# Rework of the score path: batch-to-partition layout, the layer 3 matmuls, the score transpose and PSUM bank use, the score bias, and the order of startup loads and vector steps

A Trainium2 kernel in raw Bass, reviewed for correctness before it was run.

## The reference

~~~python
import numpy as np
import jax
import jax.numpy as jnp
def _softmax(x, axis=-1):
    return jax.nn.softmax(x, axis=axis)
def _gelu(x):
    return jax.nn.gelu(x, approximate=True)
def _silu(x):
    return jax.nn.silu(x)
def _sigmoid(x):
    return jax.nn.sigmoid(x)
def _layernorm(x, axis=-1, eps=1e-05):
    m = jnp.mean(x, axis=axis, keepdims=True)
    v = jnp.var(x, axis=axis, keepdims=True)
    return (x - m) / jnp.sqrt(v + eps)
def _scatter_add(tgt, idx, src, axis=0):
    return tgt.at[idx].add(src)
def _segment_sum(src, seg, n):
    return jax.ops.segment_sum(src, seg, n)
kernel_name = 'mk_rec_standalone_d1_rec_r8_ede5ce'
def setup_inputs(seed: int=0):
    np.random.seed(seed)
    _w = jnp.asarray
    def _rec_inputs():
        import jax
        import jax.numpy as jnp
        _rk = jax.random.key(seed)
        r_mask = jax.random.randint(jax.random.fold_in(_rk, 1), (512, 200), 0, 2, jnp.int32)
        return r_mask
    r_mask = _rec_inputs()
    def _L0_rec_setup():
        import jax, jax.numpy as jnp
        import numpy as np
        B, S, D = (512, 200, 64)
        POS_DIM = 2
        H1, H2 = (80, 40)
        NEG_INF = -1000000000.0
        key = jax.random.key(seed)
        ks = jax.random.split(key, 12)
        scale = lambda fan_in: 1.0 / np.sqrt(fan_in)
        return {'sequence_emb': jax.random.normal(ks[0], (B, S, D), dtype=jnp.float32), 'target_emb': jax.random.normal(ks[1], (B, D), dtype=jnp.float32), 'mask': jax.random.randint(ks[2], (B, S), 0, 2, dtype=jnp.int32), 'pos_emb': jax.random.normal(ks[3], (S, POS_DIM), dtype=jnp.float32) * 0.02, 'proj_w': jax.random.normal(ks[4], (D + POS_DIM, D), dtype=jnp.float32) * scale(D + POS_DIM), 'proj_b': jnp.zeros((D,), dtype=jnp.float32), 'w1': jax.random.normal(ks[5], (4 * D, H1), dtype=jnp.float32) * scale(4 * D), 'b1': jnp.zeros((H1,), dtype=jnp.float32), 'w2': jax.random.normal(ks[6], (H1, H2), dtype=jnp.float32) * scale(H1), 'b2': jnp.zeros((H2,), dtype=jnp.float32), 'w3': jax.random.normal(ks[7], (H2, 1), dtype=jnp.float32) * scale(H2), 'b3': jnp.zeros((1,), dtype=jnp.float32)}
    _L0_rec_all = _L0_rec_setup()
    _L0_rec_in = {k: v for k, v in _L0_rec_all.items() if k in ('sequence_emb', 'target_emb', 'pos_emb', 'proj_w', 'proj_b', 'w1', 'b1', 'w2', 'b2', 'w3', 'b3')}
    del _L0_rec_all
    return {'r_mask': r_mask, 'L0_rec_sequence_emb': _L0_rec_in['sequence_emb'], 'L0_rec_target_emb': _L0_rec_in['target_emb'], 'L0_rec_pos_emb': _L0_rec_in['pos_emb'], 'L0_rec_proj_w': _L0_rec_in['proj_w'], 'L0_rec_proj_b': _L0_rec_in['proj_b'], 'L0_rec_w1': _L0_rec_in['w1'], 'L0_rec_b1': _L0_rec_in['b1'], 'L0_rec_w2': _L0_rec_in['w2'], 'L0_rec_b2': _L0_rec_in['b2'], 'L0_rec_w3': _L0_rec_in['w3'], 'L0_rec_b3': _L0_rec_in['b3']}
def reference(r_mask, L0_rec_sequence_emb, L0_rec_target_emb, L0_rec_pos_emb, L0_rec_proj_w, L0_rec_proj_b, L0_rec_w1, L0_rec_b1, L0_rec_w2, L0_rec_b2, L0_rec_w3, L0_rec_b3):
    import jax
    import jax.numpy as jnp
    def _L0_rec_ref(sequence_emb, target_emb, mask, pos_emb, proj_w, proj_b, w1, b1, w2, b2, w3, b3):
        import jax, jax.numpy as jnp
        import numpy as np
        B, S, D = (512, 200, 64)
        POS_DIM = 2
        H1, H2 = (80, 40)
        NEG_INF = -1000000000.0
        tgt = jnp.broadcast_to(target_emb[:, None, :], (B, S, D))
        pos = jnp.broadcast_to(pos_emb[None, :, :], (B, S, POS_DIM))
        tgt = jnp.concatenate([tgt, pos], axis=-1) @ proj_w + proj_b
        din = jnp.concatenate([tgt, sequence_emb, tgt - sequence_emb, tgt * sequence_emb], axis=-1)
        h = jax.nn.sigmoid(din @ w1 + b1)
        h = jax.nn.sigmoid(h @ w2 + b2)
        score = (h @ w3 + b3)[..., 0]
        score = jnp.where(mask == 0, jnp.float32(NEG_INF), score)
        attn = jax.nn.softmax(score, axis=-1)
        return jnp.einsum('bs,bsd->bd', attn, sequence_emb)
    y = _L0_rec_ref(L0_rec_sequence_emb, L0_rec_target_emb, r_mask, L0_rec_pos_emb, L0_rec_proj_w, L0_rec_proj_b, L0_rec_w1, L0_rec_b1, L0_rec_w2, L0_rec_b2, L0_rec_w3, L0_rec_b3)
    return y
_drawn_inputs = setup_inputs
def setup_inputs(seed=0):
    import zlib
    import numpy as np
    out = dict(_drawn_inputs(seed))
    spreads = {'L0_rec_proj_b': (0.0, 2.0), 'L0_rec_b1': (0.0, 2.0), 'L0_rec_b2': (0.0, 2.0)}
    factors = {'L0_rec_pos_emb': 64.0}
    for name, (base, spread) in spreads.items():
        noise = np.random.default_rng([zlib.crc32(name.encode()), seed]).standard_normal(out[name].shape)
        drawn = base * np.exp(spread * noise) if base else spread * noise
        out[name] = jnp.asarray(drawn.astype(out[name].dtype))
    for name, factor in factors.items():
        out[name] = (out[name] * factor).astype(out[name].dtype)
    return out
~~~

## The kernel before

This version passed the check below.

Parts that the change does not touch are left out, as marked.

~~~python
import concourse.bass as bass
from concourse import mybir
from contextlib import ExitStack
def din_attention_program(nc, r_mask, seq, target, pos_emb, proj_w, proj_b, w1, b1, w2, b2, w3, b3, out):
    fp32 = mybir.dt.float32
    i32 = mybir.dt.int32
    ALU = mybir.AluOpType
    ACT = mybir.ActivationFunctionType
    AX = mybir.AxisListType
    B, S, D = seq.shape
    H1, H2 = w2.shape
    POS = pos_emb.shape[1]
    P = 128
    Q = B // P
    NP = S // 2
    NQ = S // 4
    NGRP = S // 8
    BLK = 16
    NBLK = -(-S // BLK)
    TILE = 32
    NT = P // TILE
    PPT = BLK // 2 // NT
    SQ = B // TILE
    HALF = 64
    HB = H1 - HALF
    SHARED = NBLK - 3
    KEPT = {SHARED: 2, SHARED + 1: 1, SHARED + 2: 0}
    NEG_INF = -1000000000.0
    LOWEST = -3.0e38
    NX, NZA, NZB, NG, NE, RING, SQRING = 8, 4, 2, 12, 3, 2, 4
    def steps_of(c):
        return min(BLK, S - c * BLK)
    def pairs_of(c):
        return steps_of(c) // 2
    def last_pair(c):
        return (c * BLK + steps_of(c)) // 2 - 1
    def block_of_last_group(g):
        c = g * 8 // BLK
        return c if 0 <= g < NGRP and 4 * g + 3 == last_pair(c) else None
    L2_LAG, L3_LAG, ST_LAG = 1, 2, 3
    seq_v = seq.rearrange("(q p) s d -> p q s d", p=P)
    seq_sq = seq.rearrange("(r k) (m i) (h d) -> i h r k m d", r=TILE, i=2, h=2)
    mask_v = r_mask.rearrange("(q p) s -> p q s", p=P)
    tgt_v = target.rearrange("(q p) d -> p q d", p=P)
    out_v = out.rearrange("(q p) d -> p q d", p=P)
    ctx = ExitStack()
    with ctx:
        ctx.enter_context(nc.allow_non_contiguous_dma(reason="squares of 32 features, small vectors, the position table"))
        def sb(name, shape, dt=fp32):
            return ctx.enter_context(nc.sbuf_tensor(name, shape, dt))
        def ps(name, n=512):
            return ctx.enter_context(nc.psum_tensor(name, [P, n], fp32))
        def sem(name):
            return ctx.enter_context(nc.semaphore(name))
# ... lines 55 to 81 left out
        UA = sb("UA", [P, 512])
        UB = sb("UB", [P, 512])
        b1_2 = sb("b1_2", [P, 2])
        VA = sb("VA", [P, S])
        VB = sb("VB", [P, NGRP])
# ... lines 87 to 93 left out
        bias3 = sb("bias3", [P, 1])
        X1 = [sb(f"X1_{r}", [P, 4, 512]) for r in range(NX // 4)]
        X2 = [sb(f"X2_{r}", [P, 512]) for r in range(NX)]
        HidA = [sb(f"HidA{r}", [P, 2, 512]) for r in range(NZA)]
        HidB = [sb(f"HidB{r}", [P, 512]) for r in range(NZB)]
        G = [sb(f"G{r}", [P, 512]) for r in range(NG)]
        rows = [sb(f"rows{r}", [P, 512]) for r in range(2)]
        masked = [sb(f"masked{r}", [P, Q, BLK + 1]) for r in range(2)]
        shifted = [sb(f"shifted{r}", [P, Q, BLK + 1]) for r in range(2)]
        E = [sb(f"E{r}", [P, Q, BLK + 1]) for r in range(NE)]
        mix = sb("mix", [P, Q, BLK, D + 1])
        mix_v = [sb("mix_v0", [P, 3 * D * BLK]), sb("mix_v1", [P, 2 * D * BLK])]
        acc = sb("acc", [P, Q, D + 1])
        inv = sb("inv", [P, Q, 1])
        result = sb("result", [P, Q, D])
        pA = ps("pA", 1024)
        pB = ps("pB")
        pT = ps("pT")
        pL2 = [ps(f"pL2{i}") for i in range(4)]
        def bank3(c):
            return {NBLK - 2: pA[:, 512:1024], NBLK - 1: pL2[0]}.get(c, pB)
        def bank_st(c):
            return {NBLK - 2: pA[:, 512:1024], NBLK - 1: pL2[1]}.get(c, pL2[0])
        sums = {NBLK - 2: pL2[2], NBLK - 1: pL2[3]}
        crossed = {NBLK - 2: pT, NBLK - 1: pL2[0]}
        s_seq = [sem(f"seq_loaded{r}") for r in range(RING)]
        s_sq = [sem(f"squares_loaded{r}") for r in range(SQRING)]
        s_first = [sem(f"first_quads_loaded{u}") for u in range(4)]
        s_tgt = sem("target_loaded")
# ... lines 123 to 140 left out
        s_zb = sem("targets_added_last_units")
        s_ha = sem("hidden1_first_units_done")
        s_hb = sem("hidden1_last_units_done")
        s_l2 = sem("layer2_done")
        s_g = sem("hidden2_done")
        s_l3 = sem("layer3_done")
        s_rows = sem("rows_copied")
        s_st = sem("scores_transposed")
        s_fill = sem("scores_preset")
        s_soft = sem("softmax_step")
        s_exp = sem("exp_done")
        s_mix = sem("block_read")
        s_tree = sem("sum_step")
        s_sum = sem("block_summed")
# ... lines 155 to 157 left out
        s_crossed = sem("crossed_sum_done")
        s_back = sem("crossed_sum_copied")
        s_added = sem("tensor_sum_done")
        s_last = sem("vector_last_step")
        s_fin = sem("final_step")
        s_out = sem("output_stored")
        SOFT, PART, LAST = 4, 6, 4
        TGT_T, W_SET, BIAS_SET = range(1, 4)
        T_SET, P_SET, UA_SET, UB_SET, B1_SET, V_SET = range(1, 7)
        IDENT_SET, CLEAR_SET, REPEAT_SET, W2_SET, W3_SET = 2, 3, 4, 7, 9
        TGT_TR, T_MM, P_MM, U_MM, V_MM, B1_MM, W2_MM, SUM_MM = range(1, 9)
        N_W1, N_SMALL, N_W2, N_LATE = 2, 2, 3, 5
        shared_bank = {SHARED: pT, SHARED + 1: pA[:, 0:512], SHARED + 2: pB}
# ... lines 171 to 180 left out
        def quads_major(g):
            return squares[g][:, :, :, :].rearrange("p k m d -> p (k m d)")\
                .rearrange("p (a k m d) -> p a k m d", a=2, k=SQ, m=2)
        def load_first(queue, u, j):
            i, h = divmod(j, 2)
            g, a = divmod(u, 2)
# ... lines 187 to 191 left out
                            seq_sq[i, h, :, :, 4 * g:4 * g + 4, :]).then_inc(s_sq[g % SQRING], 16)
        @block.sync
        def _(sp):
            sp.dma_start(tgt_sb[:, :, :], tgt_v).then_inc(s_tgt, 16)
            sp.dma_start(proj_t2[:, :, :], proj_w[0:D, :].unsqueeze(1).to_broadcast([D, 2, D])).then_inc(s_proj, 16)
            sp.dma_start(w1_sb[0:D, :, :], w1.rearrange("(n d) h -> d n h", d=D)).then_inc(s_w1, 16)
            for u, squares_of_it in ((0, 2), (1, 3), (2, 4)):
                for j in range(squares_of_it):
                    load_first(sp, u, j)
            for g in range(2, NGRP):
                if g >= SQRING:
                    sp.wait_ge(s_x1, 2 * (g - SQRING) + 2)
                for j in range(4):
                    load_squares(sp, g, j)
                if g == 2:
                    sp.dma_start(mask_i[:, :, :], mask_v).then_inc(s_mask, 16)
                if g % 2 == 1 and g >= 5:
                    c = (g - 5) // 2
                    if c >= RING:
                        sp.wait_ge(s_mix, c - RING + 1)
                    sp.dma_start(seq_sb[c % RING][:, :, :, :], seq_v[:, :, c * BLK:(c + 1) * BLK, :])\
                      .then_inc(s_seq[c % RING], 16)
            for c in range((NGRP - 2 - 5) // 2 + 1, NBLK):
                sp.wait_ge(s_mix, c - RING + 1)
                if c - RING >= SHARED:
                    sp.wait_ge(s_part, 2)
                n = steps_of(c)
                sp.dma_start(seq_sb[c % RING][:, :, 0:n, :], seq_v[:, :, c * BLK:c * BLK + n, :])\
                  .then_inc(s_seq[c % RING], 16)
            sp.wait_ge(s_fin, 2)
            sp.dma_start(out_v, result[:, :, :]).then_inc(s_out, 16)
            sp.wait_ge(s_out, 16)
        @block.scalar
        def _(act):
            act.dma_start(proj_p2[:, :, :], proj_w[D:D + POS, :].unsqueeze(1).to_broadcast([POS, 2, D]))\
               .then_inc(s_pos, 16)
            act.dma_start(pos_t[:, :], pos_emb.rearrange("s j -> j s")).then_inc(s_pos, 16)
            act.dma_start(w1_sb[D:2 * D, :, :], w1.rearrange("(n d) h -> d n h", d=D)).then_inc(s_w1, 16)
            act.wait_ge(s_set, 1)
            nc.scalar.activation(first_act[:, :], ones[:, :], ACT.Tanh)
            for j in range(2, 4):
                load_first(act, 0, j)
            load_first(act, 1, 3)
            act.wait_ge(s_pset, T_MM)
            nc.scalar.activation(T2[:, :], pT[:, :], ACT.Copy).then_inc(s_aset, 1)
            act.wait_ge(s_pset, P_MM)
            act.wait_ge(s_pb, 16 * 2)
            for h in range(2):
                half = slice(h * D, (h + 1) * D)
                nc.scalar.activation(P_pair[half, :], pL2[3][half, h:S:2], ACT.Identity, bias=proj_b2[half, 0:1])
            nc.scalar.activation(P_t[:, :], pL2[3][0:D, 0:S], ACT.Identity, bias=proj_b2[0:D, 0:1]).then_inc(s_aset, 1)
            act.wait_ge(s_pset, U_MM)
            nc.scalar.activation(UA[:, :], pL2[0][:, :], ACT.Copy).then_inc(s_aset, 1)
            nc.scalar.activation(UB[:, :], pB[:, :], ACT.Copy).then_inc(s_aset, 1)
            act.wait_ge(s_pset, B1_MM)
            nc.scalar.activation(b1_2[:, :], pL2[2][:, 64:66], ACT.Copy, scale=0.5).then_inc(s_aset, 1)
            act.wait_ge(s_aset, B1_SET)
            for h in range(2):
                half = slice(h * HALF, (h + 1) * HALF)
                nc.scalar.activation(VA[half, 0:S - 2 * h], pL2[1][half, 2 * h:S], ACT.Identity, scale=0.5,
                                     bias=b1_2[half, 0:1])
            nc.scalar.activation(VB[:, :], pL2[2][:, 0:NGRP], ACT.Identity, scale=0.5, bias=b1_2[:, 1:2])\
              .then_inc(s_aset, 1)
            def first_units(u):
                act.wait_ge(s_za, u + 1)
                if u == 0:
                    act.wait_ge(s_aset, V_SET)
                for i in range(2):
                    h = HidA[u % NZA][:, i, :]
                    last = nc.scalar.activation(h, h, ACT.Tanh, scale=0.5, bias=VA[:, 4 * u + i:4 * u + i + 1])
                last.then_inc(s_ha, 1)
            def second_layer(p):
                act.wait_ge(s_l2, p // 4 + 1)
                if p >= NG:
                    act.wait_ge(s_l3, (p - NG) * 2 // BLK + 1)
                if p == 0:
                    act.wait_ge(s_vset, BIAS_SET)
                nc.scalar.activation(G[p % NG][:, :], pL2[p % 4][:, :], ACT.Tanh, scale=0.5, bias=bias2[:, 0:1])\
                  .then_inc(s_g, 1)
            def copy_rows(c):
                act.wait_ge(s_l3, c + 1)
                if c >= 2:
                    act.wait_ge(s_st, c - 1)
                nc.scalar.activation(rows[c % 2][:, :].rearrange("p (r k) -> p r k", k=SQ),
                                     bank3(c)[:, :].rearrange("p (k r) -> p r k", r=TILE), ACT.Identity,
                                     bias=bias3[:, 0:1]).then_inc(s_rows, 1)
            def exponentials(c):
                act.wait_ge(s_soft, SOFT * c + 3)
                w = steps_of(c) + 1
                k = KEPT.get(c, Q)
                if k < Q:
                    if c > SHARED:
                        act.wait_ge(s_za, NQ)
                    nc.scalar.activation(exp_v(c), shifted[c % 2][:, k:Q, 0:w], ACT.Exp).then_inc(s_exp_v, 1)
                if k == 0:
                    return
                if c >= NE:
                    act.wait_ge(s_sum, c - NE + 1)
                nc.scalar.activation(E[c % NE][:, 0:k, 0:w], shifted[c % 2][:, 0:k, 0:w], ACT.Exp).then_inc(s_exp, 1)
            for n in range(NGRP + L2_LAG):
                g = n - L2_LAG
                if 0 <= g < NGRP:
                    act.wait_ge(s_zb, g + 1)
                    nc.scalar.activation(HidB[g % NZB][:, :], HidB[g % NZB][:, :], ACT.Tanh, scale=0.5,
                                         bias=VB[:, g:g + 1]).then_inc(s_hb, 1)
                c = block_of_last_group(n - ST_LAG)
                if c is not None and c < NBLK - 2:
                    exponentials(c)
                if n < NGRP:
                    first_units(2 * n)
                c = block_of_last_group(n - L3_LAG)
                if c is not None and c < NBLK - 2:
                    copy_rows(c)
                if 0 <= g < NGRP:
                    for j in range(4):
                        second_layer(4 * g + j)
                if n < NGRP:
                    first_units(2 * n + 1)
            copy_rows(NBLK - 2)
            copy_rows(NBLK - 1)
            exponentials(NBLK - 2)
            exponentials(NBLK - 1)
            for c in (NBLK - 2, NBLK - 1):
                k = Q - KEPT[c]
                act.wait_ge(s_crossed, c - SHARED)
                nc.scalar.activation(rows[c % 2][:, 0:k * D], crossed[c][:, 0:k * D], ACT.Copy).then_inc(s_back, 1)
        @block.tensor
        def _(pe):
            def warm(count, bank=pA[:, 512:1024]):
                for _ in range(count):
                    nc.tensor.matmul(bank[:, 0:P], ident[:, :], ident[:, :], start=True, stop=True)
            pe.wait_ge(s_set, 2)
            warm(3)
            pe.wait_ge(s_tgt, 16)
            for q in range(Q):
                last = nc.tensor.transpose(pA[0:D, q * P:(q + 1) * P], tgt_sb[:, q, :], ident[:, :])
            last.then_inc(s_pset, 1)
            warm(2)
            pe.wait_ge(s_vset, TGT_T)
            pe.wait_ge(s_proj, 16)
            nc.tensor.matmul(pT[:, :], proj_t2[:, :, :].rearrange("k a m -> k (a m)"), tgt_t[:, :],
# ... lines 333 to 373 left out
            def layer1_first(u):
# ... lines 375 to 377 left out
                for w, x in ((w_seq[:, 0:HALF], x1), (w1_sb[:, 3, 0:HALF], x2)):
                    for k in range(2):
                        for i in range(2):
                            half = slice(i * D, (i + 1) * D)
                            last = nc.tensor.matmul(pA[k * HALF:(k + 1) * HALF, i * 512:(i + 1) * 512], w[half, :],
                                                    x(2 * u + k)[half, :], start=(x is x1), stop=(x is x2))
                last.then_inc(s_l1a, 1)
            def layer1_last(g):
                if g >= 1:
                    pe.wait_ge(s_zb, g)
                for n, x in ((0, x1), (1, x2)):
                    for j in range(4):
                        last = nc.tensor.matmul(pB[32 * j:32 * j + 32, :], wB_2d(n), x(4 * g + j),
                                                start=(n == 0), stop=(n == 1))
                last.then_inc(s_l1b, 1)
            def layer2_first(g):
                if g >= 1:
                    pe.wait_ge(s_g, 4 * g)
                else:
                    pe.wait_ge(s_vset, BIAS_SET)
                for k in range(2):
                    u = 2 * g + k
# ... lines 400 to 405 left out
            def layer2_last(g):
                pe.wait_ge(s_hb, g + 1)
                for j in range(4):
                    quarter = slice(32 * j, 32 * j + 32)
                    last = nc.tensor.matmul(pL2[j][:, :], w2B[quarter, :, :].rearrange("k a m -> k (a m)"),
                                            HidB[g % NZB][quarter, :], start=False, stop=True)
                last.then_inc(s_l2, 1)
            def layer3(c, groups):
                if c < NBLK - 2:
                    pe.wait_ge(s_zb, groups)
                else:
                    pe.wait_ge(s_za, NQ)
                pe.wait_ge(s_g, last_pair(c) + 1)
                per = pairs_of(c) // NT
                for k in range(per):
                    for j in range(NT):
                        p = c * BLK // 2 + j * per + k
                        last = nc.tensor.matmul(bank3(c)[j * TILE:(j + 1) * TILE, :], w3s[:, k, :], G[p % NG][:, :],
                                                start=(k == 0), stop=(k == per - 1))
                last.then_inc(s_l3, 1)
            def transpose_scores(c):
                pe.wait_ge(s_rows, c + 1)
                for q in range(Q):
                    last = nc.tensor.transpose(bank_st(c)[:, q * P:(q + 1) * P], rows[c % 2][:, q * P:(q + 1) * P],
                                               ident[:, :])
                last.then_inc(s_st, 1)
            setup_targets()
            setup_biases()
            setup_layer1_bias()
            warm(6)
            def add_products(c, part):
                n, k = steps_of(c) // 2, Q - KEPT[c]
                pe.wait_ge(s_prod, 2 * (c - SHARED - 1) + part + 1)
                if c == NBLK - 2:
                    pe.wait_ge(s_part, PART)
                for x in range(part * n, part * n + n):
                    for h in range(2):
# ... lines 443 to 448 left out
                if part == 1:
                    last.then_inc(s_crossed, 1)
            def bring_back(c):
                k = Q - KEPT[c]
                pe.wait_ge(s_back, c - SHARED)
                for h in range(2):
                    half = slice(h * HALF, (h + 1) * HALF)
                    there = slice((1 - h) * HALF, (2 - h) * HALF)
                    last = nc.tensor.matmul(sums[c][there, 0:k * D], ident[half, half], rows[c % 2][half, 0:k * D],
                                            start=False, stop=True)
                last.then_inc(s_added, 1)
            def keep_clock(count):
                for _ in range(count):
                    nc.tensor.matmul(sums[NBLK - 1][:, :], ident[:, :], X2[0][:, :], start=True, stop=True)
            for n in range(NGRP + L2_LAG):
# ... lines 464 to 471 left out
                if c is not None:
                    pe.wait_ge(s_soft, SOFT * (c + 1))
                if 0 <= g < NGRP:
                    layer2_first(g)
                if n == NGRP - 1:
                    layer2_last(g)
                if n < NGRP:
                    layer1_first(2 * n + 1)
                c = block_of_last_group(n - L3_LAG)
                if c is not None and n < NGRP:
                    layer3(c, n)
                if 0 <= g < NGRP and n != NGRP - 1:
                    layer2_last(g)
                if n < NGRP:
                    if c is not None:
                        pe.wait_ge(s_rows, c + 1)
                    layer1_last(n)
                    if c is not None:
                        pe.wait_ge(s_g, 4 * g + 1)
                        transpose_scores(c)
            layer3(NBLK - 2, NGRP)
            layer3(NBLK - 1, NGRP)
            transpose_scores(NBLK - 2)
            transpose_scores(NBLK - 1)
            keep_clock(2)
            add_products(NBLK - 2, 0)
            add_products(NBLK - 2, 1)
            add_products(NBLK - 1, 0)
            bring_back(NBLK - 2)
            add_products(NBLK - 1, 1)
            bring_back(NBLK - 1)
        @block.gpsimd
        def _(pool):
            nc.gpsimd.memset(ones[:, :], 1.0)
            nc.gpsimd.memset(ident[:, :], 0.0).then_inc(s_set, 1)
            pool.wait_ge(s_set, 1)
            nc.gpsimd.affine_select(out=ident[:, :], in_=ident[:, :], compare_op=ALU.not_equal, fill=1.0, base=0,
                                    pattern=[[-1, P]], channel_multiplier=1).then_inc(s_set, 1)
            for h in range(2):
                pool.dma_start(proj_b2[h * D:(h + 1) * D, :], proj_b.rearrange("(d a) -> d a", a=1)).then_inc(s_pb, 16)
            b1_row = b1.rearrange("(a h) -> a h", a=1)
            pool.dma_start(b1_a[:, :, :], b1_row[:, 0:HALF].unsqueeze(1).to_broadcast([1, 2, HALF])).then_inc(s_small, 16)
            pool.dma_start(b1_b[:, :, :], b1_row[:, HALF:H1].unsqueeze(1).to_broadcast([1, 8, HB])).then_inc(s_small, 16)
            pool.dma_start(w2_raw[:, :], w2).then_inc(s_w2, 16)
            for h in range(2):
                pool.dma_start(w2_two[h * HALF:(h + 1) * HALF, :], w2[0:HALF, :]).then_inc(s_w2, 16)
            pool.wait_ge(s_zero, 1)
            for h in range(2):
                pool.dma_start(b2_2[h * HALF:h * HALF + H2, :], b2.rearrange("(h a) -> h a", a=1)).then_inc(s_late, 16)
                pool.dma_start(w3_2[h * HALF:h * HALF + H2, :], w3).then_inc(s_late, 16)
            pool.dma_start(b3_sb[:, :], b3.rearrange("(a b) -> a b", a=1).to_broadcast([P, 1])).then_inc(s_late, 16)
            nc.gpsimd.memset(w2s[:, :, :], 0.0)
            nc.gpsimd.memset(w2A[:, :], 0.0)
            nc.gpsimd.memset(w3s[:, :, :], 0.0).then_inc(s_set, 1)
            pool.wait_ge(s_set, CLEAR_SET)
            nc.gpsimd.tensor_copy(repeat[HALF:H1, :, :], ident[HALF:H1, HALF:H1].unsqueeze(1).to_broadcast([HB, 8, HB]))\
              .then_inc(s_set, 1)
            pool.wait_ge(s_set, REPEAT_SET)
            pool.wait_ge(s_w2, 16 * N_W2)
            nc.gpsimd.tensor_scalar(w2A[:, 0:H2], w2_two[:, :], 0.5, None, ALU.mult).then_inc(s_set, 1)
            for i in range(2):
                pool.wait_ge(s_set, REPEAT_SET + 1 + i)
                nc.gpsimd.tensor_scalar(w2s[:, i, 0:H2], w2_raw[:, :], 0.5, None, ALU.mult).then_inc(s_set, 1)
            pool.wait_ge(s_late, 16 * N_LATE)
            flat = w3s[:, :, :].rearrange("p k c -> p (k c)")
            for i in range(2):
                half = slice(i * HALF, i * HALF + H2)
                pool.wait_ge(s_set, W2_SET + i)
                nc.gpsimd.tensor_scalar(flat[half, i::TILE + 2], w3_2[half, :].to_broadcast([H2, PPT]), 0.5, None,
                                        ALU.mult).then_inc(s_set, 1)
            pool.wait_ge(s_set, W3_SET)
            for j in range(4):
                load_first(pool, 3, j)
            for r in range(2):
                nc.gpsimd.memset(masked[r][:, :, 1:BLK + 1], NEG_INF).then_inc(s_fill, 1)
            nc.gpsimd.memset(acc[:, :, :], 0.0).then_inc(s_tree, 1)
            steps = 1
            for c in range(NBLK - 1):
                n = steps_of(c)
                e = E[c % NE]
                pool.wait_ge(s_exp, c + 1)
                pool.wait_ge(s_seq[c % RING], 16 * (c // RING + 1))
                if c == 0:
                    pool.wait_ge(s_tree, steps)
                else:
                    pool.wait_ge(s_sum, c)
                if c + 2 < NBLK:
                    nc.gpsimd.memset(masked[c % 2][:, :, 1:BLK + 1], NEG_INF).then_inc(s_fill, 1)
                k = KEPT.get(c, Q)
                nc.gpsimd.tensor_tensor(mix[:, 0:k, 0:n, 0:D], seq_sb[c % RING][:, 0:k, 0:n, :],
                                        e[:, 0:k, 1:n + 1].unsqueeze(3).to_broadcast([P, k, n, D]), ALU.mult)\
                  .then_inc(s_mix, 1)
                nc.gpsimd.tensor_copy(mix[:, 0:k, 0:n, D], e[:, 0:k, 1:n + 1]).then_inc(s_tree, 1)
                nc.gpsimd.tensor_tensor(acc[:, 0:k, :], acc[:, 0:k, :], e[:, 0:k, 0:1].to_broadcast([P, k, D + 1]),
                                        ALU.mult).then_inc(s_tree, 1)
                steps += 2
                pool.wait_ge(s_mix, c + 1)
                while n > 1:
                    n //= 2
                    pool.wait_ge(s_tree, steps)
                    nc.gpsimd.tensor_tensor(mix[:, 0:k, 0:n, :], mix[:, 0:k, 0:n, :], mix[:, 0:k, n:2 * n, :], ALU.add)\
                      .then_inc(s_tree, 1)
                    steps += 1
                pool.wait_ge(s_tree, steps)
                nc.gpsimd.tensor_tensor(acc[:, 0:k, :], acc[:, 0:k, :], mix[:, 0:k, 0, :], ALU.add).then_inc(s_sum, 1)
        @block.vector
        def _(dve):
# ... lines 579 to 605 left out
            nc.vector.tensor_reduce(parity[:, :, :], ident[:, :].rearrange("p (j i h) -> p i j h", j=4, i=2), AX.XY,
                                    ALU.add).then_inc(s_zero, 1)
            dve.wait_ge(s_w1, 16 * N_W1)
            for h, n, h0, h1 in ((0, 2, 0, HALF), (1, 8, HALF, H1)):
# ... lines 610 to 615 left out
            for h in range(2):
# ... lines 617 to 620 left out
                last = nc.vector.tensor_tensor(wB[half, 2, h, :], w1_sb[half, 0, HALF:H1], w1_sb[half, 2, HALF:H1],
                                               ALU.add)
            last.then_inc(s_vset, 1)
            transpose_quad(0)
            dve.wait_ge(s_aset, P_SET)
# ... lines 626 to 628 left out
            def layer2_weights():
                dve.wait_ge(s_zero, 3)
                dve.wait_ge(s_pset, W2_MM)
                for i in range(2):
                    nc.vector.tensor_scalar(w2B[:, i, 0:H2], pL2[2][:, 0:H2], parity[:, i, :], 0.5, ALU.mult, ALU.mult)
                dve.wait_ge(s_pset, SUM_MM)
                nc.vector.tensor_scalar(bias2[:, :], pL2[1][:, 0:1], b2_2[:, 0:1], 0.5, ALU.add, ALU.mult)
                nc.vector.tensor_tensor(bias3[:, :], pL2[1][:, 8:9], b3_sb[:, :], ALU.add).then_inc(s_vset, 1)
            def share_products(c, x):
                n, q0 = steps_of(c), KEPT[c]
                k = Q - q0
                prod = mix_v[1][:, 0:k * D * n].rearrange("p (q d s) -> p q s d", q=k, d=D)
                dve.wait_ge(s_exp_v, c - SHARED + 1)
                dve.wait_ge(s_seq[c % RING], 16 * (c // RING + 1))
                nc.vector.tensor_tensor(prod[:, x:x + 1, :, :], seq_sb[c % RING][:, q0 + x:q0 + x + 1, 0:n, :],
                                        exp_v(c)[:, x:x + 1, 1:n + 1].unsqueeze(3).to_broadcast([P, 1, n, D]),
                                        ALU.mult).then_inc(s_part, 1)
            def share_sum(c):
                n, q0 = steps_of(c), KEPT[c]
                k = Q - q0
# ... lines 649 to 651 left out
                nc.vector.tensor_tensor(acc[:, q0:Q, :], acc[:, q0:Q, :], e[:, :, 0:1].to_broadcast([P, k, D + 1]),
                                        ALU.mult).then_inc(s_part, 1)
                nc.vector.tensor_reduce(part[:, :, D:D + 1], e[:, :, 1:n + 1], AX.X, ALU.add).then_inc(s_part, 1)
                dve.wait_ge(s_part, k)
                nc.vector.tensor_reduce(part[:, :, 0:D], prod, AX.X, ALU.add).then_inc(s_part, 1)
                dve.wait_ge(s_part, PART - 1)
                nc.vector.tensor_tensor(acc[:, q0:Q, :], acc[:, q0:Q, :], part, ALU.add).then_inc(s_part, 1)
            def last_products(c, part):
                n, q0 = steps_of(c), KEPT[c]
                k = Q - q0
                dve.wait_ge(s_exp_v, c - SHARED + 1)
                dve.wait_ge(s_seq[c % RING], 16 * (c // RING + 1))
                if c == NBLK - 1:
                    dve.wait_ge(s_part, PART)
                x = slice(part * n // 2, (part + 1) * n // 2)
                nc.vector.tensor_tensor(products_v(c)[:, :, x, :], seq_sb[c % RING][:, q0:Q, x, :],
                                        exp_v(c)[:, :, 1 + x.start:1 + x.stop].unsqueeze(3)
                                        .to_broadcast([P, k, n // 2, D]), ALU.mult).then_inc(s_prod, 1)
            def last_sums(c):
                n, q0 = steps_of(c), KEPT[c]
# ... lines 672 to 674 left out
                if c == SHARED + 1:
                    dve.wait_ge(s_part, PART)
                else:
                    dve.wait_ge(s_last, done)
                dve.wait_ge(s_sum, c)
                nc.vector.tensor_reduce(part[:, :, D:D + 1], e[:, :, 1:n + 1], AX.X, ALU.add).then_inc(s_last, 1)
                nc.vector.tensor_tensor(acc[:, q0:Q, :], acc[:, q0:Q, :], e[:, :, 0:1].to_broadcast([P, k, D + 1]),
                                        ALU.mult).then_inc(s_last, 1)
                dve.wait_ge(s_last, done + 2)
                nc.vector.tensor_tensor(acc[:, q0:Q, D:D + 1], acc[:, q0:Q, D:D + 1], part[:, :, D:D + 1], ALU.add)\
                  .then_inc(s_last, 1)
                dve.wait_ge(s_added, c - SHARED)
                nc.vector.tensor_tensor(acc[:, q0:Q, 0:D], acc[:, q0:Q, 0:D],
                                        sums[c][:, 0:k * D].rearrange("p (q d) -> p q d", q=k), ALU.add)\
                  .then_inc(s_last, 1)
            def softmax_step(c):
                n = steps_of(c)
                x = n // NT
                scores = bank_st(c)[:, :].rearrange("p (q j x) -> p q j x", q=Q, j=NT)[:, :, :, 0:x]
                new_max = bank_st(c)[:, :].rearrange("p (q x) -> p q x", q=Q)[:, :, TILE - 1:TILE]
                dve.wait_ge(s_st, c + 1)
                dve.wait_ge(s_fill, c + 1)
                if c == 0:
                    dve.wait_ge(s_mask, 16)
                nc.vector.copy_predicated(
                    masked[c % 2][:, :, 1:n + 1].rearrange("p q (j x) -> p q j x", j=NT),
                    mask_i[:, :, c * BLK:c * BLK + n].rearrange("p q (j x) -> p q j x", j=NT),
                    scores).then_inc(s_soft, 1)
                dve.wait_ge(s_soft, SOFT * c + 1)
                nc.vector.tensor_reduce(new_max, masked[c % 2][:, :, 0:n + 1], AX.X, ALU.max).then_inc(s_soft, 1)
                dve.wait_ge(s_soft, SOFT * c + 2)
                if c >= 2:
                    dve.wait_ge(s_exp, c - 1)
                nc.vector.tensor_tensor(shifted[c % 2][:, :, 0:n + 1], masked[c % 2][:, :, 0:n + 1],
                                        new_max.to_broadcast([P, Q, n + 1]), ALU.subtract).then_inc(s_soft, 1)
                nc.vector.tensor_copy(masked[(c + 1) % 2][:, :, 0:1], new_max).then_inc(s_soft, 1)
            def targets_first(u):
                dve.wait_ge(s_l1a, u + 1)
                if u >= NZA:
                    dve.wait_ge(s_l2, (u - NZA) // 2 + 1)
                nc.vector.tensor_tensor(HidA[u % NZA][:, :, :], pA[:, :].rearrange("p (i b) -> p i b", i=2),
                                        UA[:, :].unsqueeze(1).to_broadcast([P, 2, 512]), ALU.add).then_inc(s_za, 1)
            def targets_last(g):
                dve.wait_ge(s_l1b, g + 1)
                if g >= NZB:
                    dve.wait_ge(s_l2, g - NZB + 1)
                nc.vector.tensor_tensor(HidB[g % NZB][:, :], pB[:, :], UB[:, :], ALU.add).then_inc(s_zb, 1)
            dve.wait_ge(s_aset, UB_SET)
            targets_first(0)
            for n in range(NGRP):
                if 0 <= n - 1 < NGRP:
                    targets_last(n - 1)
                c = block_of_last_group(n - ST_LAG)
                if c is not None:
                    softmax_step(c)
                if n + 1 < NGRP:
                    transpose_quad(2 * n + 2)
                if 0 < n < NGRP:
                    targets_first(2 * n)
                if n + 1 < NGRP:
                    products(2 * n + 2)
                if n == 0:
                    targets_first(1)
                if n + 1 < NGRP:
                    transpose_quad(2 * n + 3)
                if n == NGRP - 1:
                    share_products(SHARED, 0)
                if 0 < n < NGRP:
                    targets_first(2 * n + 1)
                if n == 0:
                    layer2_weights()
                if n + 1 < NGRP:
                    products(2 * n + 3)
            targets_last(NGRP - 1)
            share_products(SHARED, 1)
            share_sum(SHARED)
            softmax_step(NBLK - 2)
# ... lines 752 to 757 left out
            last_sums(NBLK - 1)
            dve.wait_ge(s_last, 2 * LAST)
            nc.vector.reciprocal(inv[:, :, :], acc[:, :, D:D + 1]).then_inc(s_fin, 1)
            dve.wait_ge(s_fin, 1)
            nc.vector.tensor_tensor(result[:, :, :], acc[:, :, 0:D], inv[:, :, :].to_broadcast([P, Q, D]), ALU.mult)\
              .then_inc(s_fin, 1)
_INS = ['r_mask', 'L0_rec_sequence_emb', 'L0_rec_target_emb', 'L0_rec_pos_emb', 'L0_rec_proj_w', 'L0_rec_proj_b',
        'L0_rec_w1', 'L0_rec_b1', 'L0_rec_w2', 'L0_rec_b2', 'L0_rec_w3', 'L0_rec_b3']
def kernel(**inputs):
# ... lines 767 to 772 left out
    for name in _INS:
        a = _np.ascontiguousarray(inputs[name])
        arrays[f"in_{name}"] = a
        args.append(nc.dram_tensor(f"in_{name}", a.shape, _mybir.dt.from_np(a.dtype), kind="ExternalInput").ap())
    b, _, d = inputs['L0_rec_sequence_emb'].shape
    out = nc.dram_tensor("out_dram", (b, d), _mybir.dt.float32, kind="ExternalOutput").ap()
# ... lines 779 to 782 left out
~~~

## The change

The change removes the scalar-engine copy and the four tensor-engine transposes between layer 3 and the softmax. Layer 3 now puts all steps of a block into the first rows of each 32-partition quadrant, one quadrant per 128 batch columns, so a single 32×32-block vector transpose yields the scores. Sequence, mask and output follow the matching batch order `(r j q)`. The score bias is not added to the scores; it is subtracted from the masked fill value instead, which leaves the softmax unchanged.

~~~diff
--- before.py
+++ after.py
@@ -18,9 +18,9 @@
     BLK = 16
     NBLK = -(-S // BLK)
     TILE = 32
     NT = P // TILE
-    PPT = BLK // 2 // NT
+    PPT = BLK // 2
     SQ = B // TILE
     HALF = 64
     HB = H1 - HALF
     SHARED = NBLK - 3
@@ -37,13 +37,13 @@
     def block_of_last_group(g):
         c = g * 8 // BLK
         return c if 0 <= g < NGRP and 4 * g + 3 == last_pair(c) else None
     L2_LAG, L3_LAG, ST_LAG = 1, 2, 3
-    seq_v = seq.rearrange("(q p) s d -> p q s d", p=P)
+    seq_v = seq.rearrange("(r j q) s d -> j r q s d", j=NT, q=Q)
     seq_sq = seq.rearrange("(r k) (m i) (h d) -> i h r k m d", r=TILE, i=2, h=2)
-    mask_v = r_mask.rearrange("(q p) s -> p q s", p=P)
+    mask_v = r_mask.rearrange("(r j q) s -> j r q s", j=NT, q=Q)
     tgt_v = target.rearrange("(q p) d -> p q d", p=P)
-    out_v = out.rearrange("(q p) d -> p q d", p=P)
+    out_v = out.rearrange("(r j q) d -> j r q d", j=NT, q=Q)
     ctx = ExitStack()
     with ctx:
         ctx.enter_context(nc.allow_non_contiguous_dma(reason="squares of 32 features, small vectors, the position table"))
         def sb(name, shape, dt=fp32):
@@ -96,9 +96,9 @@
         X2 = [sb(f"X2_{r}", [P, 512]) for r in range(NX)]
         HidA = [sb(f"HidA{r}", [P, 2, 512]) for r in range(NZA)]
         HidB = [sb(f"HidB{r}", [P, 512]) for r in range(NZB)]
         G = [sb(f"G{r}", [P, 512]) for r in range(NG)]
-        rows = [sb(f"rows{r}", [P, 512]) for r in range(2)]
+        crossed_sb = [sb(f"crossed_sb{r}", [P, Q * D]) for r in range(2)]
         masked = [sb(f"masked{r}", [P, Q, BLK + 1]) for r in range(2)]
         shifted = [sb(f"shifted{r}", [P, Q, BLK + 1]) for r in range(2)]
         E = [sb(f"E{r}", [P, Q, BLK + 1]) for r in range(NE)]
         mix = sb("mix", [P, Q, BLK, D + 1])
@@ -110,11 +110,9 @@
         pB = ps("pB")
         pT = ps("pT")
         pL2 = [ps(f"pL2{i}") for i in range(4)]
         def bank3(c):
-            return {NBLK - 2: pA[:, 512:1024], NBLK - 1: pL2[0]}.get(c, pB)
-        def bank_st(c):
-            return {NBLK - 2: pA[:, 512:1024], NBLK - 1: pL2[1]}.get(c, pL2[0])
+            return pA[:, 512:1024] if c == NBLK - 2 else pL2[0]
         sums = {NBLK - 2: pL2[2], NBLK - 1: pL2[3]}
         crossed = {NBLK - 2: pT, NBLK - 1: pL2[0]}
         s_seq = [sem(f"seq_loaded{r}") for r in range(RING)]
         s_sq = [sem(f"squares_loaded{r}") for r in range(SQRING)]
@@ -143,10 +141,8 @@
         s_hb = sem("hidden1_last_units_done")
         s_l2 = sem("layer2_done")
         s_g = sem("hidden2_done")
         s_l3 = sem("layer3_done")
-        s_rows = sem("rows_copied")
-        s_st = sem("scores_transposed")
         s_fill = sem("scores_preset")
         s_soft = sem("softmax_step")
         s_exp = sem("exp_done")
         s_mix = sem("block_read")
@@ -160,9 +156,9 @@
         s_added = sem("tensor_sum_done")
         s_last = sem("vector_last_step")
         s_fin = sem("final_step")
         s_out = sem("output_stored")
-        SOFT, PART, LAST = 4, 6, 4
+        SOFT, PART, LAST = 5, 6, 4
         TGT_T, W_SET, BIAS_SET = range(1, 4)
         T_SET, P_SET, UA_SET, UB_SET, B1_SET, V_SET = range(1, 7)
         IDENT_SET, CLEAR_SET, REPEAT_SET, W2_SET, W3_SET = 2, 3, 4, 7, 9
         TGT_TR, T_MM, P_MM, U_MM, V_MM, B1_MM, W2_MM, SUM_MM = range(1, 9)
@@ -194,34 +190,38 @@
         def _(sp):
             sp.dma_start(tgt_sb[:, :, :], tgt_v).then_inc(s_tgt, 16)
             sp.dma_start(proj_t2[:, :, :], proj_w[0:D, :].unsqueeze(1).to_broadcast([D, 2, D])).then_inc(s_proj, 16)
             sp.dma_start(w1_sb[0:D, :, :], w1.rearrange("(n d) h -> d n h", d=D)).then_inc(s_w1, 16)
-            for u, squares_of_it in ((0, 2), (1, 3), (2, 4)):
+            for u, squares_of_it in ((0, 2), (1, 3), (2, 4), (3, 2)):
                 for j in range(squares_of_it):
                     load_first(sp, u, j)
+            def load_block(c):
+                n = steps_of(c)
+                for j in range(NT):
+                    sp.dma_start(seq_sb[c % RING][j * TILE:(j + 1) * TILE, :, 0:n, :],
+                                 seq_v[j, :, :, c * BLK:c * BLK + n, :]).then_inc(s_seq[c % RING], 16)
             for g in range(2, NGRP):
                 if g >= SQRING:
                     sp.wait_ge(s_x1, 2 * (g - SQRING) + 2)
                 for j in range(4):
                     load_squares(sp, g, j)
                 if g == 2:
-                    sp.dma_start(mask_i[:, :, :], mask_v).then_inc(s_mask, 16)
+                    for j in range(NT):
+                        sp.dma_start(mask_i[j * TILE:(j + 1) * TILE, :, :], mask_v[j]).then_inc(s_mask, 16)
                 if g % 2 == 1 and g >= 5:
                     c = (g - 5) // 2
                     if c >= RING:
                         sp.wait_ge(s_mix, c - RING + 1)
-                    sp.dma_start(seq_sb[c % RING][:, :, :, :], seq_v[:, :, c * BLK:(c + 1) * BLK, :])\
-                      .then_inc(s_seq[c % RING], 16)
+                    load_block(c)
             for c in range((NGRP - 2 - 5) // 2 + 1, NBLK):
                 sp.wait_ge(s_mix, c - RING + 1)
                 if c - RING >= SHARED:
                     sp.wait_ge(s_part, 2)
-                n = steps_of(c)
-                sp.dma_start(seq_sb[c % RING][:, :, 0:n, :], seq_v[:, :, c * BLK:c * BLK + n, :])\
-                  .then_inc(s_seq[c % RING], 16)
+                load_block(c)
             sp.wait_ge(s_fin, 2)
-            sp.dma_start(out_v, result[:, :, :]).then_inc(s_out, 16)
-            sp.wait_ge(s_out, 16)
+            for j in range(NT):
+                sp.dma_start(out_v[j], result[j * TILE:(j + 1) * TILE, :, :]).then_inc(s_out, 16)
+            sp.wait_ge(s_out, 16 * NT)
         @block.scalar
         def _(act):
             act.dma_start(proj_p2[:, :, :], proj_w[D:D + POS, :].unsqueeze(1).to_broadcast([POS, 2, D]))\
                .then_inc(s_pos, 16)
@@ -251,8 +251,10 @@
                 nc.scalar.activation(VA[half, 0:S - 2 * h], pL2[1][half, 2 * h:S], ACT.Identity, scale=0.5,
                                      bias=b1_2[half, 0:1])
             nc.scalar.activation(VB[:, :], pL2[2][:, 0:NGRP], ACT.Identity, scale=0.5, bias=b1_2[:, 1:2])\
               .then_inc(s_aset, 1)
+            for j in range(2, 4):
+                load_first(act, 3, j)
             def first_units(u):
                 act.wait_ge(s_za, u + 1)
                 if u == 0:
                     act.wait_ge(s_aset, V_SET)
@@ -267,17 +269,10 @@
                 if p == 0:
                     act.wait_ge(s_vset, BIAS_SET)
                 nc.scalar.activation(G[p % NG][:, :], pL2[p % 4][:, :], ACT.Tanh, scale=0.5, bias=bias2[:, 0:1])\
                   .then_inc(s_g, 1)
-            def copy_rows(c):
-                act.wait_ge(s_l3, c + 1)
-                if c >= 2:
-                    act.wait_ge(s_st, c - 1)
-                nc.scalar.activation(rows[c % 2][:, :].rearrange("p (r k) -> p r k", k=SQ),
-                                     bank3(c)[:, :].rearrange("p (k r) -> p r k", r=TILE), ACT.Identity,
-                                     bias=bias3[:, 0:1]).then_inc(s_rows, 1)
             def exponentials(c):
-                act.wait_ge(s_soft, SOFT * c + 3)
+                act.wait_ge(s_soft, SOFT * c + 4)
                 w = steps_of(c) + 1
                 k = KEPT.get(c, Q)
                 if k < Q:
                     if c > SHARED:
@@ -298,24 +293,19 @@
                 if c is not None and c < NBLK - 2:
                     exponentials(c)
                 if n < NGRP:
                     first_units(2 * n)
-                c = block_of_last_group(n - L3_LAG)
-                if c is not None and c < NBLK - 2:
-                    copy_rows(c)
                 if 0 <= g < NGRP:
                     for j in range(4):
                         second_layer(4 * g + j)
                 if n < NGRP:
                     first_units(2 * n + 1)
-            copy_rows(NBLK - 2)
-            copy_rows(NBLK - 1)
             exponentials(NBLK - 2)
             exponentials(NBLK - 1)
             for c in (NBLK - 2, NBLK - 1):
                 k = Q - KEPT[c]
                 act.wait_ge(s_crossed, c - SHARED)
-                nc.scalar.activation(rows[c % 2][:, 0:k * D], crossed[c][:, 0:k * D], ACT.Copy).then_inc(s_back, 1)
+                nc.scalar.activation(crossed_sb[c % 2][:, 0:k * D], crossed[c][:, 0:k * D], ACT.Copy).then_inc(s_back, 1)
         @block.tensor
         def _(pe):
             def warm(count, bank=pA[:, 512:1024]):
                 for _ in range(count):
@@ -409,27 +399,23 @@
                     quarter = slice(32 * j, 32 * j + 32)
                     last = nc.tensor.matmul(pL2[j][:, :], w2B[quarter, :, :].rearrange("k a m -> k (a m)"),
                                             HidB[g % NZB][quarter, :], start=False, stop=True)
                 last.then_inc(s_l2, 1)
-            def layer3(c, groups):
+            def layer3(c):
+                if c == NBLK - 2:
+                    pe.wait_ge(s_za, NQ)
                 if c < NBLK - 2:
-                    pe.wait_ge(s_zb, groups)
+                    pe.wait_ge(s_g, last_pair(c) + 2)
                 else:
-                    pe.wait_ge(s_za, NQ)
-                pe.wait_ge(s_g, last_pair(c) + 1)
-                per = pairs_of(c) // NT
-                for k in range(per):
+                    pe.wait_ge(s_g, last_pair(c) + 1)
+                for k in range(pairs_of(c)):
+                    p = c * BLK // 2 + k
+                    columns = G[p % NG][:, :]
                     for j in range(NT):
-                        p = c * BLK // 2 + j * per + k
-                        last = nc.tensor.matmul(bank3(c)[j * TILE:(j + 1) * TILE, :], w3s[:, k, :], G[p % NG][:, :],
-                                                start=(k == 0), stop=(k == per - 1))
+                        last = nc.tensor.matmul(bank3(c)[j * TILE:(j + 1) * TILE, 0:P],
+                                                w3s[:, k, :], columns[:, j * P:(j + 1) * P], start=(k == 0),
+                                                stop=(k == pairs_of(c) - 1))
                 last.then_inc(s_l3, 1)
-            def transpose_scores(c):
-                pe.wait_ge(s_rows, c + 1)
-                for q in range(Q):
-                    last = nc.tensor.transpose(bank_st(c)[:, q * P:(q + 1) * P], rows[c % 2][:, q * P:(q + 1) * P],
-                                               ident[:, :])
-                last.then_inc(s_st, 1)
             setup_targets()
             setup_biases()
             setup_layer1_bias()
             warm(6)
@@ -453,9 +439,9 @@
                 pe.wait_ge(s_back, c - SHARED)
                 for h in range(2):
                     half = slice(h * HALF, (h + 1) * HALF)
                     there = slice((1 - h) * HALF, (2 - h) * HALF)
-                    last = nc.tensor.matmul(sums[c][there, 0:k * D], ident[half, half], rows[c % 2][half, 0:k * D],
+                    last = nc.tensor.matmul(sums[c][there, 0:k * D], ident[half, half], crossed_sb[c % 2][half, 0:k * D],
                                             start=False, stop=True)
                 last.then_inc(s_added, 1)
             def keep_clock(count):
                 for _ in range(count):
@@ -476,24 +462,17 @@
                 if n == NGRP - 1:
                     layer2_last(g)
                 if n < NGRP:
                     layer1_first(2 * n + 1)
-                c = block_of_last_group(n - L3_LAG)
-                if c is not None and n < NGRP:
-                    layer3(c, n)
                 if 0 <= g < NGRP and n != NGRP - 1:
                     layer2_last(g)
                 if n < NGRP:
-                    if c is not None:
-                        pe.wait_ge(s_rows, c + 1)
                     layer1_last(n)
-                    if c is not None:
-                        pe.wait_ge(s_g, 4 * g + 1)
-                        transpose_scores(c)
-            layer3(NBLK - 2, NGRP)
-            layer3(NBLK - 1, NGRP)
-            transpose_scores(NBLK - 2)
-            transpose_scores(NBLK - 1)
+                c = block_of_last_group(n - L3_LAG)
+                if c is not None and n < NGRP:
+                    layer3(c)
+            layer3(NBLK - 2)
+            layer3(NBLK - 1)
             keep_clock(2)
             add_products(NBLK - 2, 0)
             add_products(NBLK - 2, 1)
             add_products(NBLK - 1, 0)
@@ -539,25 +518,27 @@
                 pool.wait_ge(s_set, W2_SET + i)
                 nc.gpsimd.tensor_scalar(flat[half, i::TILE + 2], w3_2[half, :].to_broadcast([H2, PPT]), 0.5, None,
                                         ALU.mult).then_inc(s_set, 1)
             pool.wait_ge(s_set, W3_SET)
-            for j in range(4):
-                load_first(pool, 3, j)
+            def preset(r):
+                nc.gpsimd.tensor_scalar(masked[r][:, :, 1:BLK + 1], bias3[:, :].unsqueeze(2).to_broadcast([P, Q, BLK]),
+                                        NEG_INF, None, ALU.add).then_inc(s_fill, 1)
+            pool.wait_ge(s_vset, BIAS_SET)
             for r in range(2):
-                nc.gpsimd.memset(masked[r][:, :, 1:BLK + 1], NEG_INF).then_inc(s_fill, 1)
+                preset(r)
             nc.gpsimd.memset(acc[:, :, :], 0.0).then_inc(s_tree, 1)
             steps = 1
             for c in range(NBLK - 1):
                 n = steps_of(c)
                 e = E[c % NE]
                 pool.wait_ge(s_exp, c + 1)
-                pool.wait_ge(s_seq[c % RING], 16 * (c // RING + 1))
+                pool.wait_ge(s_seq[c % RING], 64 * (c // RING + 1))
                 if c == 0:
                     pool.wait_ge(s_tree, steps)
                 else:
                     pool.wait_ge(s_sum, c)
                 if c + 2 < NBLK:
-                    nc.gpsimd.memset(masked[c % 2][:, :, 1:BLK + 1], NEG_INF).then_inc(s_fill, 1)
+                    preset(c % 2)
                 k = KEPT.get(c, Q)
                 nc.gpsimd.tensor_tensor(mix[:, 0:k, 0:n, 0:D], seq_sb[c % RING][:, 0:k, 0:n, :],
                                         e[:, 0:k, 1:n + 1].unsqueeze(3).to_broadcast([P, k, n, D]), ALU.mult)\
                   .then_inc(s_mix, 1)
@@ -632,15 +613,16 @@
                 for i in range(2):
                     nc.vector.tensor_scalar(w2B[:, i, 0:H2], pL2[2][:, 0:H2], parity[:, i, :], 0.5, ALU.mult, ALU.mult)
                 dve.wait_ge(s_pset, SUM_MM)
                 nc.vector.tensor_scalar(bias2[:, :], pL2[1][:, 0:1], b2_2[:, 0:1], 0.5, ALU.add, ALU.mult)
-                nc.vector.tensor_tensor(bias3[:, :], pL2[1][:, 8:9], b3_sb[:, :], ALU.add).then_inc(s_vset, 1)
+                nc.vector.tensor_scalar(bias3[:, :], pL2[1][:, 8:9], b3_sb[:, 0:1], -1.0, ALU.add, ALU.mult)\
+                  .then_inc(s_vset, 1)
             def share_products(c, x):
                 n, q0 = steps_of(c), KEPT[c]
                 k = Q - q0
                 prod = mix_v[1][:, 0:k * D * n].rearrange("p (q d s) -> p q s d", q=k, d=D)
                 dve.wait_ge(s_exp_v, c - SHARED + 1)
-                dve.wait_ge(s_seq[c % RING], 16 * (c // RING + 1))
+                dve.wait_ge(s_seq[c % RING], 64 * (c // RING + 1))
                 nc.vector.tensor_tensor(prod[:, x:x + 1, :, :], seq_sb[c % RING][:, q0 + x:q0 + x + 1, 0:n, :],
                                         exp_v(c)[:, x:x + 1, 1:n + 1].unsqueeze(3).to_broadcast([P, 1, n, D]),
                                         ALU.mult).then_inc(s_part, 1)
             def share_sum(c):
@@ -659,9 +641,9 @@
             def last_products(c, part):
                 n, q0 = steps_of(c), KEPT[c]
                 k = Q - q0
                 dve.wait_ge(s_exp_v, c - SHARED + 1)
-                dve.wait_ge(s_seq[c % RING], 16 * (c // RING + 1))
+                dve.wait_ge(s_seq[c % RING], 64 * (c // RING + 1))
                 if c == NBLK - 1:
                     dve.wait_ge(s_part, PART)
                 x = slice(part * n // 2, (part + 1) * n // 2)
                 nc.vector.tensor_tensor(products_v(c)[:, :, x, :], seq_sb[c % RING][:, q0:Q, x, :],
@@ -688,22 +670,21 @@
                                         sums[c][:, 0:k * D].rearrange("p (q d) -> p q d", q=k), ALU.add)\
                   .then_inc(s_last, 1)
             def softmax_step(c):
                 n = steps_of(c)
-                x = n // NT
-                scores = bank_st(c)[:, :].rearrange("p (q j x) -> p q j x", q=Q, j=NT)[:, :, :, 0:x]
-                new_max = bank_st(c)[:, :].rearrange("p (q x) -> p q x", q=Q)[:, :, TILE - 1:TILE]
-                dve.wait_ge(s_st, c + 1)
+                scores = bank3(c)[:, P:2 * P].rearrange("p (q x) -> p q x", q=Q)
+                new_max = scores[:, :, TILE - 1:TILE]
+                dve.wait_ge(s_l3, c + 1)
+                nc.vector.transpose(bank3(c)[:, P:2 * P], bank3(c)[:, 0:P]).then_inc(s_soft, 1)
+                dve.wait_ge(s_soft, SOFT * c + 1)
                 dve.wait_ge(s_fill, c + 1)
                 if c == 0:
-                    dve.wait_ge(s_mask, 16)
-                nc.vector.copy_predicated(
-                    masked[c % 2][:, :, 1:n + 1].rearrange("p q (j x) -> p q j x", j=NT),
-                    mask_i[:, :, c * BLK:c * BLK + n].rearrange("p q (j x) -> p q j x", j=NT),
-                    scores).then_inc(s_soft, 1)
-                dve.wait_ge(s_soft, SOFT * c + 1)
+                    dve.wait_ge(s_mask, 64)
+                nc.vector.copy_predicated(masked[c % 2][:, :, 1:n + 1], mask_i[:, :, c * BLK:c * BLK + n],
+                                          scores[:, :, 0:n]).then_inc(s_soft, 1)
+                dve.wait_ge(s_soft, SOFT * c + 2)
                 nc.vector.tensor_reduce(new_max, masked[c % 2][:, :, 0:n + 1], AX.X, ALU.max).then_inc(s_soft, 1)
-                dve.wait_ge(s_soft, SOFT * c + 2)
+                dve.wait_ge(s_soft, SOFT * c + 3)
                 if c >= 2:
                     dve.wait_ge(s_exp, c - 1)
                 nc.vector.tensor_tensor(shifted[c % 2][:, :, 0:n + 1], masked[c % 2][:, :, 0:n + 1],
                                         new_max.to_broadcast([P, Q, n + 1]), ALU.subtract).then_inc(s_soft, 1)
@@ -720,30 +701,32 @@
                     dve.wait_ge(s_l2, g - NZB + 1)
                 nc.vector.tensor_tensor(HidB[g % NZB][:, :], pB[:, :], UB[:, :], ALU.add).then_inc(s_zb, 1)
             dve.wait_ge(s_aset, UB_SET)
             targets_first(0)
-            for n in range(NGRP):
-                if 0 <= n - 1 < NGRP:
+            transpose_quad(2)
+            products(2)
+            targets_first(1)
+            transpose_quad(3)
+            layer2_weights()
+            targets_first(2)
+            products(3)
+            targets_last(0)
+            for n in range(1, NGRP):
+                if n > 1:
                     targets_last(n - 1)
                 c = block_of_last_group(n - ST_LAG)
                 if c is not None:
                     softmax_step(c)
                 if n + 1 < NGRP:
                     transpose_quad(2 * n + 2)
-                if 0 < n < NGRP:
+                if n > 1:
                     targets_first(2 * n)
                 if n + 1 < NGRP:
                     products(2 * n + 2)
-                if n == 0:
-                    targets_first(1)
-                if n + 1 < NGRP:
                     transpose_quad(2 * n + 3)
                 if n == NGRP - 1:
                     share_products(SHARED, 0)
-                if 0 < n < NGRP:
-                    targets_first(2 * n + 1)
-                if n == 0:
-                    layer2_weights()
+                targets_first(2 * n + 1)
                 if n + 1 < NGRP:
                     products(2 * n + 3)
             targets_last(NGRP - 1)
             share_products(SHARED, 1)
~~~

## The check

The check is the build for the chip, then a run in the instruction-level simulator with its race detector on. The run must end, and the outputs must be finite and agree with the reference within bounds. The ways it can end:

A. it passes
B. a data race: two accesses to the same memory (SBUF, PSUM or DRAM) that nothing orders, a PSUM bank conflict among them
C. a semaphore race: a wait that different increments can meet, or an increment or clear that is not ordered with a wait and can change what the wait sees
D. deadlock or hang: instructions wait on each other for ever, whether the build finds the cycle, the simulator stops, or the run times out
E. NaN or inf turns up in an output or on the way
F. wrong values: finite, but they differ from the reference by more than the check allows
G. a read of memory that was never written or still holds another tile's data, or an access out of bounds
H. the build refuses the kernel: no space, an operand or instruction that the hardware rules do not allow, or a check of the builder such as low-precision accumulation
I. the chip stops the program with an error

## The review, before the run

**Layout.** Columns of `G` are `k*32 + r` for batch `r*16 + k`, as the old `"p (k r)"` copy shows. Slice `j` holds `k = 4j + q`, so layer 3 writes `bank3[32j + step, 32q + r]`. The Trainium skill (VectorE: DVE Perf Modes) says the vector transpose works on independent 32×32 blocks. The result is `[32j + r, 32q + step]`, batch `16r + 4j + q`, which is what `"(r j q) s d -> j r q s d"` gives for sequence, mask and output.

**`w3s`.** With `PPT = 8` the flat view has 256 columns. `i::34` picks 8 of them (0..238 or 1..239), so pair `k` lands in rows `2k + i`. All 32 columns are cleared first, so every transposed element is written. The declaration is not shown. It must use `PPT`, and the hidden sum behind `pL2[1][:, 8:9]` must not depend on it; column 0 of `w3s[:, 0, :]` is unchanged.

**Accumulation.** The four `j` groups interleave with `start=(k == 0)`, each in its own quadrant, so no start clears another group's bits (PSUM page of the Trainium skill).

**`pL2[0]`, the place of least trust.** It now serves layer 2, layer 3 and the softmax.
- - For `c` up to 10, block `c` ends in group `g_c = 2c+1`. `layer3(c)` runs at the end of PE trip `g_c+2`, after `layer2_last(g_c+1)`.
- `pe.wait_ge(s_g, last_pair(c) + 2)` means pair `4(g_c+1)` is done, which is the scalar read of `pL2[0]`.
- The vector engine waits `s_l3 >= c+1`. PE trip `g_c+3` waits `SOFT * (c + 1)`, all five steps, before `layer2_first`.
- Block 10 runs in trip 23 and is awaited in trip 24.
- Block 11 uses the upper half of `pA` after `s_za >= 50`. Block 12 uses `pL2[0]` after `s_g >= 100`.
- `add_products(12, 0)` rewrites `pL2[0]` after `s_prod >= 3`. The vector engine issues that product after the last softmax read of the bank.

**`s_soft`.** Increments per block: transpose 1, predicated copy 2, max 3, subtract 4, carry 5. The waits at +1, +2 and +3, and the scalar wait at +4, match.

**DMA counts.**
- `s_seq` gains 64 per block, and all visible waits use 64. A slot is refilled only after `s_mix`, whose producer had waited for the full count. Block 12 also waits `s_part >= 2`.
- `s_mask` is awaited at 64 and `s_out` at `16 * NT`.
- Unit 3 gets two loads from SP and two from ACT, four in total.

**`G` ring.** Pairs `8c+12` onward overwrite block `c` and wait `s_l3 >= c+1`. Layer 3 itself needs only pairs up to `8c+8`, so there is no cycle.

**Vector prologue.** `targets_first(2)` needs `layer1_first(2)`, hence quad 2 and `targets_first(1)`, both earlier. `targets_last(0)` needs only quads 0 and 1. `layer2_weights` still precedes `targets_first(2)`. ACT issues its unit 3 loads after setup work that needs no later vector step. Every target, quad and product is still issued once.

**Preset.** Pool waits `BIAS_SET`, which is the increment on `bias3`. There are 2 + 11 fills for 13 blocks. Refilling `masked[c % 2]` waits for `s_exp`, which follows the subtract that read it. `bias3` is SBUF, so Pool may read it.

**Numerics.** Scores without the bias against `-1e9 - bias` are the old values shifted by a constant. The carried maximum uses the same shift, and the initial lowest value still gives exp = 0.

**Operand rules.** The transpose is fp32, PSUM to PSUM, on disjoint columns. VectorE may read PSUM and write 4-byte PSUM elements. Each later vector step has at most one PSUM tensor input. `[P,1,1]` broadcast to `[P,Q,BLK]` is ordinary.

**Space.** `rows` shrinks by 2 KiB per partition and `w3s` grows by 768 bytes. The widest `crossed_sb` use is 256 columns, exactly its size.

The remaining doubt is hidden code: a leftover use of `rows`, `s_rows` or `s_st`, or a builder rule on a PSUM transpose.

A 86%, B 4%, C 1%, D 2%, E 1%, F 2%, G 1%, H 3%, I 0%

Forecast: A

## The result

The version passed the check. It also gave the right result on a Trainium2 chip.

## Which parts matter

Each of these was run through the same check:

- the change without its part at lines 164 to 223 (from `SOFT, PART, LAST = 4, 6, 4`) of the kernel before: was refused by the build ("IndexError: slice (Some(0), Some(16), None) for dimension 2 is out of range [0, 4] for [4, 32, 4, 200, 64] /   line 758, in kernel: din_attention_program(nc, *args, out) /   line 189, in din_attention_program: @block.sync")

## Why

The version passed the check and gave the right result on the chip. The layout and the new sharing of `pL2[0]` carried the most risk.

**Layout.** Layer 3 writes slice `j` of the batch columns to partitions `j * TILE` onward. A column of `G` is `k*32 + r` for batch `16r + k`. With `k = 4j + q`, the block-wise transpose puts batch `16r + 4j + q` at partition `32j + r`, block `q`. That is the order of `"(r j q) s d -> j r q s d"`, and the mask and output views use the same order. Moving some of these views with their transfers and not the others would mix up batch rows (not run).

**`w3s`.** `PPT = BLK // 2` gives a flat view of 256 columns. `i::TILE + 2` then picks eight of them per parity, so pair `k` lands in rows `2k` and `2k + 1`. The other columns are zero from the memset, so the transpose reads only written data.

**Accumulation.** Four groups are open at once in one bank, each in its own 32-partition quadrant. The Trainium skill (PSUM — Partial Sum Buffer) limits the clearing of bits by a first matmul to the bank and the quadrants it writes. Packing the slices into columns of one quadrant, with `start=(k == 0)` on each, would have lost partial sums (not run).

**`pL2[0]`.** For `c` up to 10, block `c` ends in group `2c + 1`. In tensor trip `2c + 3`, `layer2_last(2c + 2)` comes before `layer3(c)`.
- The wait `last_pair(c) + 2` is `8c + 9`. It covers pair `8c + 8`, the one ScalarE reads from `pL2[0]`. With `+ 1`, layer 3 could overwrite that pair while it was being read (not run).
- Trip `2c + 4` waits for `SOFT * (c + 1)` before `layer2_first`, so all five vector steps on the bank are over. The line that sets `c` there is left out.
- Block 12 uses `pL2[0]` for its scores and then for its crossed sum. `add_products` waits for `s_prod >= 3`. The product behind that count waits for the exponentials of block 12, so VectorE must issue it after `softmax_step(12)` and after the last read of the bank.

Block 11 uses the upper half of `pA`, after `s_za` shows that every read by `targets_first` is done. Layer 3 no longer uses `pB`, which is why `layer1_last` can drop its `s_rows` wait.

**Counts.** The softmax makes five increments per block. Its own waits at +1, +2 and +3 and ScalarE's at +4 each follow the step they need. With +3 kept on ScalarE, the exponential would not be ordered after the subtraction (not run). Four loads of 16 per block match the waits at `64 * (c // RING + 1)`. The fills are 2 + 11 for 13 blocks.

**Numerics.** Dropping a constant from every score leaves the softmax unchanged. At 1e9 the fp32 spacing is 64, so `NEG_INF` plus a bias of a few units rounds back to -1e9. The bias in the fill therefore has almost no effect, and a pass is no proof that its sign is right.

**The part left out.** Without the part at lines 164 to 223, the build refused: a slice 0 to 16 met dimension 2 of size 4 in `[4, 32, 4, 200, 64]`. So the new view and the new loads must go together. The stop came in the sync block, before the new counts were tried, so that run says nothing about them. No single wait was tested alone, and several setup and tail lines are left out.

## On a chip

The run on Trainium2 gave the right result, so one run at these shapes is known to be right. A simulator pass alone would have left the VectorE transpose from the first quarter of a PSUM bank to the second open: the transpose table of the Trainium skill (VectorE: DVE Perf Modes) gives SBUF as that path's destination and does not mention this use. Nothing shown covers other timings or repeated runs on the chip.

## The review in hindsight

The forecast was right. The deciding step was the trace of `pL2[0]`: `pe.wait_ge(s_g, last_pair(c) + 2)` was worked out as pair `4(g_c+1)`, the very read that shares the bank. The release was then tied to "all five steps" before the next `layer2_first`. The index check of `32j + r` against `"(r j q) s d -> j r q s d"` closed the largest risk of wrong values.

Two places were thinner than they read. "The old values shifted by a constant" ignores that fp32 at 1e9 has a spacing of 64, so the fill hardly moves; this does no harm here, because an unmasked score drives either fill to zero. The transpose was accepted from the general PSUM access rule, although the skill's own table names SBUF as its destination. The review did keep a builder rule on that transpose among its remaining doubts.

## What to carry to other kernels

When a change moves a result into a PSUM bank that other stages use, list every reader and writer of that bank in program order, and recompute the wait for the last earlier reader: here that was one pair more than the data needed. When a view's batch order changes, carry one index through every load, mask and store; the left-out part was refused for a slice out of range, which does not test the order. When one load becomes several on one semaphore, raise every wait to the new total, and check that the next set of loads on that semaphore cannot start before the earlier set has fully landed.
